# A change to a kernel

A Trainium2 kernel in raw Bass. Each change is traced through the code before it is run; then its result is given, and at the end why.

## The inputs

The reference program's inputs, by name, type and shape:

~~~text
x: float32 [16, 128, 256]
ctx_1024: float32 [16, 128, 256]
L0_attn_Wq: float32 [256, 1024]
L0_attn_Wk: float32 [256, 1024]
L0_attn_Wv: float32 [256, 1024]
L0_attn_Wg: float32 [256, 1024]
L0_attn_Wo: float32 [1024, 256]
L0_xattn_W: float32 [256, 256]
L0_ffn_gate_w: float32 [8, 256]
L0_ffn_down_w: float32 [8, 64, 256]
L0_ffn_down_b: float32 [8, 64]
L0_ffn_up_w: float32 [8, 256, 64]
L0_ffn_up_b: float32 [8, 256]
~~~

## The kernel

This version passes the check below. Parts that the changes do not touch are left out, as marked.

~~~python
from contextlib import ExitStack
import numpy as np
import concourse.bass as bass
from concourse import mybir
P = 128
F32 = mybir.dt.float32
F32R = mybir.dt.float32r
U32 = mybir.dt.uint32
ALU = mybir.AluOpType
ACT = mybir.ActivationFunctionType
AX = mybir.AxisListType.X
LN_EPS = 1e-5
# ... lines 13 to 15 left out
BLOCK = 32
OUTER = LEVELS - 1
# ... lines 18 to 20 left out
def shape_constants(sequences):
# ... lines 22 to 27 left out
    lanes = np.stack([np.arange(P) % (P // 2), np.arange(P)], axis=1).astype(np.float32)
    return ident, owned, lanes
def decoder_kernel(nc, x, ctx, ctxT, wq, wk, wv, wg, wo, xwT, gateT, expert, up_b,
                   ident_c, owned_c, lanes_c, out):
    B, T, D = x.shape
    H = wq.shape[1] // P
    KC = D // P
    GB = 4
    NG = B // GB
    N = GB * T
    U = NG * H
    E = gateT.shape[1]
    BN = expert.shape[0] // E
    TOP_K = 2
    assert T == P and D == 256 and N == 512 and E == 8 and TOP_K * BN == P and H == 8
    with ExitStack() as stack:
        def sb(name, shape, dt=F32):
            return stack.enter_context(nc.sbuf_tensor(name, shape, dt))
        def bank(name):
            return stack.enter_context(nc.psum_tensor(name, [P, 512], F32))
        def sem(name):
            return stack.enter_context(nc.semaphore(name))
# ... lines 50 to 52 left out
        wo_sb = sb("wo_sb", [P, H, D])
        xw_sb = sb("xw_sb", [P, KC, D])
        gate_sb = sb("gate_sb", [P, KC, E])
        upb_sb = sb("upb_sb", [P, D])
        ident = sb("ident", [P, P])
        N_IN = GB * BLOCK
        owned = sb("owned", [P, INNER, N_IN])
# ... lines 60 to 66 stand in the diff
        ctxT_sb = sb("ctxT_sb", [P, KC, GB, T])
        stats = sb("stats", [P, GB, 6])
        mean_var = sb("mean_var", [P, GB, 2])
        var_eps = sb("var_eps", [P, GB])
        rstd = sb("rstd", [P, GB])
        xn = sb("xn", [P, GB, D])
# ... lines 73 to 76 left out
        states = sb("states", [P, 2 * OUTER + 5, N])
# ... lines 78 to 85 left out
        x_mid = sb("x_mid", [P, GB, D])
# ... lines 87 to 90 left out
        hidden = probs
# ... lines 92 to 95 left out
        pooled = sb("pooled", [P, KC, GB])
        gated = sb("gated", [P, KC, GB, E])
        logits = sb("logits", [P, GB, E])
        gate_max = sb("gate_max", [P, GB])
        gate_exp = sb("gate_exp", [P, GB, E])
        gate_sum = sb("gate_sum", [P, GB])
        top_val = sb("top_val", [P, GB, 8])
        top_idx = sb("top_idx", [P, GB, 8], U32)
        row_idx = sb("row_idx", [P, GB], U32)
# ... lines 105 to 107 left out
        weight_e = sb("weight_e", [P, GB])
        weight_col = sb("weight_col", [P, GB])
        sel = sb("sel", [P, GB, 2 * D + 1])
# ... lines 111 to 118 left out
        AT_NEAR, AT_FAR, AT_NORM = 0, 2 * BLOCK, 6 * BLOCK
        HALF = BLOCK // 2
        ROW = 3 * HALF
        w_hi, w_split, xT_hi, xT_lo = sem("w_hi"), sem("w_split"), sem("xT_hi"), sem("xT_lo")
        wk_in, wg_in, wq_in, wv_in = (sem(n) for n in ("wk_in", "wg_in", "wq_in", "wv_in"))
        w_in, c_in, ctx_in, ctxT_in, out_free = (
            sem(n) for n in ("w_in", "c_in", "ctx_in", "ctxT_in", "out_free"))
        sel_in = (sem("sel_in0"), sem("sel_in1"))
        x_in = (sem("x_in0"), sem("x_in1"))
        ident_in, consts_set = sem("ident_in"), sem("consts_set")
        g_mm, q_mm, k_mm, v_mm, norm_mm, level_mm, o_mm, oT_mm, wo_mm, tail_mm = (
            sem(n) for n in ("g_mm", "q_mm", "k_mm", "v_mm", "norm_mm", "level_mm", "o_mm", "oT_mm", "wo_mm",
                             "tail_mm"))
        alpha_set, q_set, q_sq_set, k_set, k_sq_set, carry_set, near_out, attnT_set, oT_set = (
            sem(n) for n in ("alpha_set", "q_set", "q_sq_set", "k_set", "k_sq_set", "carry_set", "near_out",
                             "attnT_set", "oT_set"))
        decayed, span_set, kept, norm_sq_set, v_set, o_set = (
            sem(n) for n in ("decayed", "span_set", "kept", "norm_sq_set", "v_set", "o_set"))
        rk_set, rq_set, ln_stat, ln_var, ln_rstd, ln_out = (
            sem(n) for n in ("rk_set", "rq_set", "ln_stat", "ln_var", "ln_rstd", "ln_out"))
        x2T_set, probs_set, probsT_set, x3T_set, keys_set, downT_set, gelu_set, gate_exp_set = (
            sem(n) for n in ("x2T_set", "probs_set", "probsT_set", "x3T_set", "keys_set", "downT_set", "gelu_set",
                             "gate_exp_set"))
        mid_set, row_stat, max_set, rsum_set, cross_set, pooled_set, gated_set, logits_in, gate_max_set, logits_set = (
            sem(n) for n in ("mid_set", "row_stat", "max_set", "rsum_set", "cross_set", "pooled_set", "gated_set",
# ... lines 144 to 149 stand in the diff
            i, h = divmod(n, H)
            t = i - 1
            found = []
            if place == "S" and h == 3 and t >= 0:
                found = [("scores", t, 0)]
            if place == "S" and h == 4 and t >= 0:
# ... lines 156 to 158 left out
            if place == "S" and h == 0 and 2 <= i < NG:
                found = [("hid", i - 2, 0)]
# ... lines 161 to 164 left out
            if place == "B" and h == 3 and i + 1 < NG:
                found = [("xT", i + 1, 0), ("xT", i + 1, 1)]
            if place == "S" and h == 6 and t >= 0:
                found = [("gate", t, 0)]
            if place == "A" and h in (6, 7):
                found = [("keys", i, h - 6)]
            if place == "B" and h == 7 and 0 <= t < NG - 2:
                found = [("downT", t, 0), ("downT", t, 1)]
            if place == "B" and h == 0 and 2 <= i < NG:
                found = [("up", i - 2, 0), ("up", i - 2, 1)]
            return found
        def fill_order():
            order = [("xT", 0, 0), ("xT", 0, 1), ("k", 0), ("g", 0), ("q", 0), ("k", 1)]
            for n in range(U):
# ... lines 179 to 183 left out
                    order.append(("oT", n - 2))
                if n + 2 < U:
                    order.append(("k", n + 2))
                order.extend(tail_slot(n, "A"))
                if n >= 1:
                    order.append(("o", n - 1))
# ... lines 190 to 196 stand in the diff
        FILL = {name: j for j, name in enumerate(ORDER)}
        TAIL = {}
        for name in ORDER:
            if len(name) == 3:
                TAIL[name] = len(TAIL) + 1
        def freed_by(name):
            kind, n = name[0], name[1]
            if len(name) == 2:
# ... lines 205 to 210 stand in the diff
                    "hid": (gelu_set, n + 1), "up": (out_set, pair)}[kind]
        def ring_of(name):
            return ring[FILL[name] % 4]
        NORMS = [("x", 0)]
        for i in range(NG):
            NORMS.extend([("mid", i - 1)] if i > 0 else [])
            NORMS.extend([("x", i + 1)] if i + 1 < NG else [])
            NORMS.extend([("cross", i - 1)] if i > 0 else [])
        NORM_AT = {name: j for j, name in enumerate(NORMS)}
# ... lines 220 to 226 stand in the diff
        def up_home(b):
            if b == GB - 1:
                return ring_of(("up", NG - 2, 1))[:, 0:D]
            return half_bank[b // 2][0][:, D * (b % 2):D * (b % 2) + D]
        def positive(engine, s, value):
            if value > 0:
                engine.wait_ge(s, value)
        def view(tensor, start, dims):
            whole = tensor[:]
            return bass.AP(whole.tensor, whole.offset + start, [list(whole.ap[0])] + dims)
# ... lines 237 to 246 left out
        def halves(l, w, decays):
            q, k = tile_q(l), tile_k(l)
            first, second = (q + w, k) if decays else (q, k + w)
            return view(states, first, [[second - first, 2], [2 * w, N // (2 * w)], [1, w]])
# ... lines 251 to 259 left out
        def _(sp):
# ... lines 261 to 275 left out
            for dst, src, s in ((stage_k, wk, wk_in), (stage_g, wg, wg_in), (stage_q, wq, wq_in),
                                (stage_v, wv, wv_in)):
                sp.dma_start(dst.rearrange("p (c n) -> p c n", c=KC),
                             src.rearrange("(c p) n -> p c n", p=P)).then_inc(s, 16)
            for dst, src in ((owned, owned_c), (lanes, lanes_c)):
                sp.dma_start(dst[:], src).then_inc(c_in, 16)
            sp.dma_start(wo_sb[:], wo.rearrange("(h p) n -> p h n", p=P)).then_inc(w_in, 16)
            load_x(1)
            for dst, src in ((xw_sb, xwT), (gate_sb, gateT)):
                sp.dma_start(dst[:], src.rearrange("(c p) n -> p c n", p=P)).then_inc(w_in, 16)
# ... lines 286 to 288 left out
            for i in range(1, NG):
                sp.wait_ge(tail_mm, TAIL["keys", i - 1, 1])
# ... lines 291 to 297 left out
                sp.wait_ge(tail_mm, TAIL["cross", i - 1, 1])
# ... lines 299 to 302 left out
            for m in range(2):
                sp.wait_ge(out_set, 2 * NG + m)
                sp.dma_start(out[B - 2 + m], last_rows[:, 2 + m]).then_inc(out_free, 16)
            sp.wait_ge(out_free, 16 * (2 * NG + 1))
        @block.gpsimd
        def _(pool):
# ... lines 309 to 313 left out
            def ln_power(name):
                at = NORM_AT[name]
                pool.wait_ge(ln_var, at + 1)
                nc.gpsimd.tensor_tensor(rstd[:], var_eps[:], neg_half[:, 0:GB], ALU.pow).then_inc(ln_rstd, 1)
            def reciprocal_norms(m):
# ... lines 319 to 321 left out
                if m + 2 < U:
                    nc.gpsimd.tensor_tensor(rnorm[:, m % 4, GB:2 * GB], norm_sq[:, GB:2 * GB],
                                            neg_half[:, GB:2 * GB], ALU.pow).then_inc(rk_set, 1)
# ... lines 325 to 327 left out
            def fetch_experts(t, sequences, k=0):
                pool.wait_ge(idx_set, t + 1 + k)
                if t < NG - 1:
                    positive(pool, out_set, 2 * t)
                else:
                    pool.wait_ge(tail_mm, TAIL["up", t - 1, k])
                for b in sequences:
                    nc.gpsimd.indirect_dma_start(
                        sel[:, b], None, expert,
                        bass.IndirectOffsetOnAxis(ap=row_idx[:, b:b + 1], axis=0)).then_inc(sel_in[b // 2], 16)
# ... lines 338 to 359 left out
            for z, step in ((0, 1), (1, 1), (0, 2), (1, 2)):
                pool.wait_ge(half_row[z], AT_VAR if step == 1 else AT_VAR2)
# ... lines 362 to 366 left out
        def _(act):
            def alpha_out(n):
                act.wait_ge(g_mm, n + 1)
                positive(act, decayed, OUTER * (n - 1) + 2 if n > 0 else 0)
                nc.scalar.activation(alpha[:], ring_of(("g", n))[:], ACT.Sigmoid).then_inc(alpha_set, 1)
            def q_out(n):
# ... lines 373 to 375 left out
                src = ring_of(("q", n))
                nc.scalar.copy(view(states, raw_q(n), ODD_LAST), view(src, 0, NATURAL)).then_inc(q_set, 1)
                positive(act, norm_mm, n + 1 if n > 0 else 0)
                nc.scalar.activation(squares[:, 0], src[:], ACT.Square).then_inc(q_sq_set, 1)
            def k_out(n):
# ... lines 381 to 384 left out
                src = ring_of(("k", n))
                nc.scalar.copy(states[:, RAW_K + n % 3], src[:]).then_inc(k_set, 1)
                positive(act, norm_mm, n)
                nc.scalar.activation(squares[:, 1], src[:], ACT.Square).then_inc(k_sq_set, 1)
            def carry_odd_k(n):
# ... lines 390 to 394 left out
                nc.scalar.copy(view(states, tile_k(1) + 1, [[2, N // 2]]),
                               view(states, raw_k(n) + 1, [[2, N // 2]])).then_inc(carry_set, 1)
# ... lines 397 to 423 left out
            def oT_out(n):
                act.wait_ge(oT_mm, n + 1)
                nc.scalar.copy(oT_sb[:, n % 2], ring_of(("oT", n))[:]).then_inc(oT_set, 1)
            def tail_to(dst, name, s):
                act.wait_ge(tail_mm, TAIL[name])
                nc.scalar.copy(dst, ring_of(name)[:]).then_inc(s, 1)
# ... lines 430 to 432 left out
            def probs_out(t):
                act.wait_ge(max_set, t + 1)
                src = ring_of(("scores", t, 0))
                for b in range(GB):
                    last = nc.scalar.activation(probs[:, b], src[:, T * b:T * b + T], ACT.Exp,
                                                bias=neg_max[:, b:b + 1], accum_out=prob_sum[:, b:b + 1])
                last.then_inc(probs_set, 1)
            def gate_exp_out(t, of=slice(0, GB), k=0):
                act.wait_ge(logits_set, t + 1 + k)
                nc.scalar.activation(gate_exp[:, of], logits[:, of], ACT.Exp).then_inc(gate_exp_set, 1)
            def downT_out(t, z):
                tail_to(downT[:, 2 * z:2 * z + 2].rearrange("p b c n -> p (b c n)"), ("downT", t, z), downT_set)
            def gelu(t):
                act.wait_ge(tail_mm, TAIL["hid", t, 0])
                src = ring_of(("hid", t, 0))
                for b in range(GB):
                    last = nc.scalar.activation(hidden[:, b], src[:, T * b:T * b + T], ACT.Gelu,
                                                bias=sel[:, b, 2 * D:2 * D + 1])
                last.then_inc(gelu_set, 1)
            def tail_part(n, place):
                i, h = divmod(n, H)
                t = i - 1
                at = (h, place)
                if at == (0, "early") and i >= 2:
                    gelu(i - 2)
                if t >= 0:
# ... lines 459 to 468 left out
                    if at == (6, "mid"):
                        gate_exp_out(t)
                if at == (3, "end") and i + 1 < NG:
# ... lines 472 to 474 left out
                if at == (7, "end") and 0 <= t < NG - 2:
# ... lines 476 to 516 left out
                    for l in range(3, INNER):
                        carry(n + 1, l)
                tail_part(n, "end")
            t = NG - 1
            expand_blocks(U - 1)
            oT_out(U - 2)
            expand_wide(U - 1)
# ... lines 524 to 530 stand in the diff
                               half_bank[z][1][:].rearrange("p (c n) -> p c n", c=KC)).then_inc(half_out[z], 1)
            def half_probs(z):
                act.wait_ge(half_row[z], AT_NEG_MAX)
                for m in range(2):
                    b = 2 * z + m
                    last = nc.scalar.activation(probs[:, b], half_bank[z][0][:, T * m:T * m + T], ACT.Exp,
                                                bias=neg_max[:, b:b + 1], accum_out=prob_sum[:, b:b + 1])
                last.then_inc(half_out[z], 1)
            def half_probsT(z):
                act.wait_ge(half_mm[z], MM_PT)
                nc.scalar.copy(probsT[:, 2 * z:2 * z + 2],
                               half_bank[z][1][:, 0:2 * T].rearrange("p (b t) -> p b t", b=2)).then_inc(half_out[z], 1)
            def half_gelu(z):
                act.wait_ge(half_mm[z], MM_HID)
                for m in range(2):
# ... lines 546 to 564 stand in the diff
            downT_out(t, 1)
            half_gelu(1)
        @block.vector
        def _(dve):
            def wait_first(s, value):
                dve.wait_ge(s, value)
                nc.vector.memset(scratch[:], 0.0)
            def ln_variance(name, src):
                at = NORM_AT[name]
                for b in range(GB):
                    last = nc.vector.bn_stats(stats[:, b], src[:, b])
# ... lines 576 to 582 left out
                nc.vector.tensor_scalar(var_eps[:], mean_var[:, :, 1], LN_EPS, None, ALU.add).then_inc(ln_var, 1)
            def ln_normalize(name, src, read):
                dve.wait_ge(ln_rstd, NORM_AT[name] + 1)
                if read is not None:
                    dve.wait_ge(tail_mm, TAIL[read])
                for b in range(GB):
                    last = nc.vector.tensor_scalar(xn[:, b], src[:, b], mean_var[:, b, 0:1], rstd[:, b:b + 1],
                                                   ALU.subtract, ALU.mult)
                last.then_inc(ln_out, 1)
            def decay(n, l):
# ... lines 593 to 597 left out
                if l < OUTER:
# ... lines 599 to 601 left out
                    nc.vector.tensor_tensor(halves(l, w, True), halves(l - 1, w, True), by, ALU.mult).then_inc(decayed, 1)
                else:
                    for operand, at, span in ((0, T - BLOCK, 2), (1, 0, 1)):
                        src, dst = (view(states, tile_q(m) + operand * N + at, [[T, GB], [1, BLOCK]])
# ... lines 606 to 617 left out
            def span_products(n):
                m = N // 2
                odd = view(alpha, 1, [[2, m]])
                nc.vector.tensor_tensor(odd, view(alpha, 0, [[2, m]]), odd, ALU.mult).then_inc(span_set, 1)
                for l in range(2, INNER + 1):
                    m = N // 2 ** l
                    src, at, step = (alpha, 1, 2) if l == 2 else (spans, span_at(l - 1), 1)
                    dve.wait_ge(span_set, INNER * n + l - 1)
                    nc.vector.tensor_tensor(spans[:, span_at(l):span_at(l) + m], view(src, at, [[2 * step, m]]),
                                            view(src, at + step, [[2 * step, m]]), ALU.mult).then_inc(span_set, 1)
            def q_decayed(n):
                dve.wait_ge(q_set, n + 1)
                dve.wait_ge(span_set, INNER * n + 1)
                nc.vector.tensor_tensor(view(states, tile_q(1), NATURAL), view(states, raw_q(n), ODD_LAST),
                                        view(alpha, 0, NATURAL), ALU.mult).then_inc(decayed, 1)
            def keep(n, k):
# ... lines 634 to 645 left out
                to = 2 ** k if k > 0 else 0
                nc.vector.copy_predicated(view(blocks, to, natural), view(owned, k * N_IN + to, natural).bitcast(U32),
                                          view(lo_bank, at, order)).then_inc(kept, 1)
# ... lines 649 to 659 left out
            def v_scaled(n):
                pair, half = n // 2, n % 2
                dve.wait_ge(v_mm, n + 1)
                dve.wait_ge(rk_set, 2 * pair + 2)
                positive(dve, o_mm, 2 * pair - 2)
                by = view(rnorm, (2 * pair - 2) % 4 * 8 + 4 + 2 * half, [[1, 2], [8, 2], [0, P]])
                nc.vector.tensor_tensor(v_sb[:, pair % 2, 2 * half:2 * half + 2],
                                        ring_of(("v", n))[:].rearrange("p (b h v) -> p b h v", b=2, h=2), by,
                                        ALU.mult).then_inc(v_set, 1)
            def o_scaled(n):
# ... lines 670 to 672 left out
                nc.vector.tensor_tensor(o_sb[:], ring_of(("o", n))[:].rearrange("p (b v) -> p b v", b=GB),
                                        rnorm[:, (n - 1) % 4, 0:GB].unsqueeze(2).broadcast_to([P, GB, P]),
                                        ALU.mult).then_inc(o_set, 1)
            def residual(t):
                positive(dve, out_free, 16 * 2 * t)
                dve.wait_ge(x_in[t % 2], 16 * (t // 2 + 1))
                for z in range(2):
                    dve.wait_ge(wo_mm, 2 * t + z + 1)
                    nc.vector.tensor_tensor(x_mid[:, 2 * z:2 * z + 2], accs[z][:].rearrange("p (b d) -> p b d", b=2),
                                            x_buf[:, t % 2, 2 * z:2 * z + 2], ALU.add).then_inc(mid_set, 1)
                dve.wait_ge(mid_set, 2 * t + 2)
            def scores_max(t):
                dve.wait_ge(tail_mm, TAIL["scores", t, 0])
                nc.vector.tensor_reduce(row_max[:], ring_of(("scores", t, 0))[:].rearrange("p (b t) -> p b t", b=GB),
                                        AX, ALU.max).then_inc(row_stat, 1)
                dve.wait_ge(row_stat, t + 1)
                nc.vector.tensor_scalar(neg_max[:], row_max[:], -1.0, None, ALU.mult).then_inc(max_set, 1)
            def probs_rsum(t):
                dve.wait_ge(probs_set, t + 1)
                nc.vector.reciprocal(prob_rsum[:], prob_sum[:]).then_inc(rsum_set, 1)
            def cross_residual(t):
                dve.wait_ge(rsum_set, t + 1)
                for z in range(2):
                    dve.wait_ge(tail_mm, TAIL["cross", t, z])
                    src = ring_of(("cross", t, z))
                    for m in range(2):
                        b = 2 * z + m
                        ins = nc.vector.scalar_tensor_tensor(
                            out=x_mid[:, b], in0=src[:, D * m:D * m + D], scalar=prob_rsum[:, b:b + 1],
                            in1=x_mid[:, b], op0=ALU.mult, op1=ALU.add)
                    ins.then_inc(cross_set, 1)
            def xT_lower(i):
                for c in range(KC):
                    dve.wait_ge(xT_hi, KC * i + c + 1)
                    nc.vector.tensor_tensor(xnT[:, i % 2, LO, c], ring_of(("xT", i, c))[:],
                                            xnT[:, i % 2, HI, c].bitcast(F32), ALU.subtract).then_inc(xT_lo, 1)
            def pool_rows(t):
                dve.wait_ge(x3T_set, KC * (t + 1))
                nc.vector.tensor_reduce(pooled[:], rowsT[:].rearrange("p c (b t) -> p c b t", b=GB), AX,
                                        ALU.add).then_inc(pooled_set, 1)
            def gate_products(t, of=slice(0, GB)):
                count = of.stop - of.start
                positive(dve, logits_in, t)
                nc.vector.tensor_tensor(gated[:, :, of], pooled[:, :, of].unsqueeze(3).broadcast_to([P, KC, count, E]),
                                        gate_sb[:].unsqueeze(2).broadcast_to([P, KC, count, E]),
                                        ALU.mult).then_inc(gated_set, 1)
            def gate_logits(t, of=slice(0, GB), k=0):
                count = of.stop - of.start
                dve.wait_ge(tail_mm, TAIL["gate", t, k])
                nc.vector.tensor_scalar(logits[:, of].rearrange("p b e -> p (b e)"),
                                        ring_of(("gate", t, k))[:, 0:count * E], 1.0 / T, None,
                                        ALU.mult).then_inc(logits_in, 1)
                dve.wait_ge(logits_in, t + 1 + k)
                nc.vector.tensor_reduce(gate_max[:, of], logits[:, of], AX, ALU.max).then_inc(gate_max_set, 1)
                dve.wait_ge(gate_max_set, t + 1 + k)
                nc.vector.tensor_tensor(logits[:, of], logits[:, of],
                                        gate_max[:, of].unsqueeze(2).broadcast_to([P, count, E]),
                                        ALU.subtract).then_inc(logits_set, 1)
            steps = [0]
            def link(ins, plain=False):
                ins.then_inc(small, 1)
                steps[0] += 1
                (wait_first if plain else dve.wait_ge)(small, steps[0])
            def choose(t, of=slice(0, GB), k=0):
                count = of.stop - of.start
                dve.wait_ge(gate_exp_set, t + 1 + k)
                link(nc.vector.tensor_reduce(gate_sum[:, of], gate_exp[:, of], AX, ALU.add))
                link(nc.vector.reciprocal(gate_sum[:, of], gate_sum[:, of]))
                link(nc.vector.tensor_tensor(gate_exp[:, of], gate_exp[:, of],
                                             gate_sum[:, of].unsqueeze(2).broadcast_to([P, count, E]), ALU.mult), True)
                for b in range(of.start, of.stop):
                    ins = nc.vector.max(top_val[:, b], gate_exp[:, b])
                link(ins, True)
                for b in range(of.start, of.stop):
                    ins = nc.vector.max_index(top_idx[:, b], top_val[:, b], gate_exp[:, b])
                link(ins)
                for z in range(2):
                    positive(dve, sel_in[z], 16 * 2 * t)
                for j in range(TOP_K):
                    of_k = slice(BN * j, BN * j + BN)
                    ins = nc.vector.tensor_scalar(row_idx[of_k, of], top_idx[of_k, of, j], float(BN), lanes[of_k, 0:1],
                                                  ALU.mult, ALU.add)
                ins.then_inc(idx_set, 1)
            def choice_weights(t, of=slice(0, GB)):
# ... lines 757 to 763 left out
                for j in range(TOP_K):
                    of_k = slice(BN * j, BN * j + BN)
                    nc.vector.tensor_copy(weight_col[of_k, of], top_w[of_k, of, j])
                link(nc.vector.tensor_tensor(weight_k[:, of], weight_k[:, of], top_w[:, of], ALU.mult))
                nc.vector.tensor_tensor(weight_e[:, of], weight_k[:, of, 0], weight_k[:, of, 1],
                                        ALU.add).then_inc(weight_e_set, 1)
            def weigh_up(t, of=slice(0, GB)):
                for z in range(2):
                    if of.start <= 2 * z < of.stop:
                        dve.wait_ge(sel_in[z], 16 * 2 * (t + 1))
                dve.wait_ge(weight_e_set, t + 1)
                up = sel[:, of, D:2 * D]
                nc.vector.tensor_tensor(up, up, weight_col[:, of].unsqueeze(2).broadcast_to([P, of.stop - of.start, D]),
                                        ALU.mult).then_inc(up_set, 1)
            def last_residual(t, of=(0, 1)):
                for z in of:
                    dve.wait_ge(tail_mm, TAIL["up", t, z])
                    two = slice(2 * z, 2 * z + 2)
                    nc.vector.tensor_tensor(x_mid[:, two], ring_of(("up", t, z))[:].rearrange("p (b d) -> p b d", b=2),
                                            x_mid[:, two], ALU.add).then_inc(out_set, 1)
# ... lines 784 to 827 left out
            def split_weights(k):
# ... lines 829 to 831 left out
                nc.vector.tensor_tensor(parts[:, LO].rearrange("p c n -> p (c n)"), whole, upper,
                                        ALU.subtract).then_inc(w_split, 1)
# ... lines 834 to 880 left out
            def done(ins, z):
                ins.then_inc(half_row[z], 1)
            def half_sum(z, step):
# ... lines 884 to 888 left out
                else:
                    dve.wait_ge(half_row[z], AT_RSUM)
                    for m in range(2):
                        b = 2 * z + m
                        ins = nc.vector.scalar_tensor_tensor(
                            out=last_rows[:, b], in0=half_bank[z][0][:, D * m:D * m + D], scalar=prob_rsum[:, b:b + 1],
                            in1=last_rows[:, b], op0=ALU.mult, op1=ALU.add)
                    done(ins, z)
            def half_variance(z, step):
                two = slice(2 * z, 2 * z + 2)
                dve.wait_ge(half_row[z], step)
                for b in (2 * z, 2 * z + 1):
                    ins = nc.vector.bn_stats(stats[:, b], last_rows[:, b])
                done(ins, z)
                dve.wait_ge(half_row[z], step + 1)
                for b in (2 * z, 2 * z + 1):
                    ins = nc.vector.bn_aggr(mean_var[:, b], stats[:, b])
                done(ins, z)
                dve.wait_ge(half_row[z], step + 2)
                done(nc.vector.tensor_scalar(var_eps[:, two], mean_var[:, two, 1], LN_EPS, None, ALU.add), z)
            def half_xn(z, count):
                dve.wait_ge(half_rstd[z], count)
                for b in (2 * z, 2 * z + 1):
                    ins = nc.vector.tensor_scalar(xn[:, b], last_rows[:, b], mean_var[:, b, 0:1], rstd[:, b:b + 1],
                                                  ALU.subtract, ALU.mult)
                done(ins, z)
            def half_max(z):
                two = slice(2 * z, 2 * z + 2)
                dve.wait_ge(half_mm[z], MM_SCORES)
                scores = half_bank[z][0][:, 0:2 * T].rearrange("p (b t) -> p b t", b=2)
                done(nc.vector.tensor_reduce(row_max[:, two], scores, AX, ALU.max), z)
                dve.wait_ge(half_row[z], AT_MAX)
                done(nc.vector.tensor_scalar(neg_max[:, two], row_max[:, two], -1.0, None, ALU.mult), z)
            def half_rsum(z):
# ... lines 923 to 932 stand in the diff
                nc.vector.tensor_tensor(last_rows[:, two], half_bank[0][0][:].rearrange("p (b d) -> p b d", b=2),
                                        last_rows[:, two], ALU.add).then_inc(out_set, 1)
                for m in range(2):
                    dve.wait_ge(half_mm[1], MM_UP + m)
                    nc.vector.tensor_tensor(last_rows[:, 2 + m], up_home(2 + m), last_rows[:, 2 + m],
                                            ALU.add).then_inc(out_set, 1)
            t = NG - 1
            pair = (slice(0, 2), slice(2, 4))
# ... lines 941 to 946 left out
            half_max(0)
            half_max(1)
            half_rsum(0)
            half_sum(0, AT_SUM2)
            half_variance(0, AT_SUM2)
            half_rsum(1)
# ... lines 953 to 970 stand in the diff
            weigh_up(t, pair[1])
            half_last()
        @block.tensor
        def _(pe):
            mm = nc.tensor.matmul
            PARTS = ((HI, HI), (HI, LO), (LO, HI))
            filled = [0]
            def fill(name):
                j = filled[0]
                assert ORDER[j] == name
                filled[0] += 1
                if j >= 4:
                    s, value = freed_by(ORDER[j - 4])
                    pe.wait_ge(s, value)
                return ring[j % 4]
            def project(w, name):
                n = name[1]
                i, h = divmod(n, H)
                dst = fill(name)
                if h == 0:
                    pe.wait_ge(xT_lo, KC * (i + 1))
                for c in range(KC):
                    for k, (a, b) in enumerate(PARTS):
                        last = mm(dst[:], w[:, a, c, P * h:P * h + P], xnT[:, i % 2, b, c],
                                  start=(c == 0 and k == 0), stop=(c == KC - 1 and k == 2))
                return last
            def project_v(n):
                i, h = divmod(n, H)
                pair, half = h // 2, h % 2
                dst = fill(("v", n))
# ... lines 1001 to 1008 left out
            def block_products(left, right, queries, at, row, columns):
                for b in range(GB):
                    for r in range(T // BLOCK):
                        start = T * b + BLOCK * r
                        to = at + b * row
# ... lines 1014 to 1056 left out
            def norms(m):
# ... lines 1058 to 1062 left out
                for a in range(2):
                    if (a == 0 and m < -1) or (a == 1 and m + 2 >= U):
                        continue
                    for b in range(GB):
                        for r in range(T // BLOCK):
                            at, to = T * b + BLOCK * r, AT_NORM + GB * a + b
# ... lines 1069 to 1071 left out
            def attend(n):
                dst = fill(("o", n))
# ... lines 1074 to 1080 left out
            def attend_transposed(n):
                dst = fill(("oT", n))
# ... lines 1083 to 1086 left out
            def output_projection(n):
# ... lines 1088 to 1093 left out
                for b in range(GB):
# ... lines 1095 to 1097 left out
                    if h == H - 1 and m == 1:
                        last.then_inc(wo_mm if i < NG - 1 else half_mm[z], 1)
            def transposed(name):
                dst = fill(name)
# ... lines 1102 to 1105 left out
            def scores(t):
                dst = fill(("scores", t, 0))
# ... lines 1108 to 1114 left out
            def probs_transposed(t):
                dst = fill(("probsT", t, 0))
# ... lines 1117 to 1120 left out
            def cross(t, z):
                dst = fill(("cross", t, z))
# ... lines 1123 to 1128 left out
            def gate(t, of=slice(0, GB), k=0):
                dst = fill(("gate", t, k))
                pe.wait_ge(gated_set, t + 1 + k)
                count = of.stop - of.start
                for c in range(KC):
                    last = mm(dst[:, 0:count * E], ones[:].broadcast_to([P, P]),
                              gated[:, c, of].rearrange("p b e -> p (b e)"), start=(c == 0), stop=(c == KC - 1))
                return last
            def cross_keys(i, j):
                dst = fill(("keys", i, j))
                pe.wait_ge(ctxT_in, 16 * KC * (i + 1))
                for c in range(KC):
                    last = mm(dst[:], xw_sb[:, c, P * j:P * j + P], ctxT_sb[:, c].rearrange("p b t -> p (b t)"),
                              start=(c == 0), stop=(c == KC - 1))
                return last
            def down_transposed(t, z):
                dst = fill(("downT", t, z))
                pe.wait_ge(sel_in[z], 16 * 2 * (t + 1))
                for m in range(2):
                    for c in range(KC):
                        to = (KC * m + c) * P
                        last = nc.tensor.transpose(dst[:, to:to + P], sel[:, 2 * z + m, P * c:P * c + P], ident[:])
                return last
            def hidden_units(t):
                dst = fill(("hid", t, 0))
                pe.wait_ge(downT_set, 2 * (t + 1))
                for b in range(GB):
                    for c in range(KC):
                        last = mm(dst[:, T * b:T * b + T], downT[:, b, c], rowsT[:, c, T * b:T * b + T],
                                  start=(c == 0), stop=(c == KC - 1))
                return last
            def up_projection(t, z):
                dst = fill(("up", t, z))
                pe.wait_ge(gelu_set, t + 1)
                pe.wait_ge(up_set, t + 1)
                for m in range(2):
                    b = 2 * z + m
                    to = dst[:, D * m:D * m + D]
                    mm(to, weight_e[:, b:b + 1].broadcast_to([P, P]), upb_sb[:], start=True, stop=False)
                    last = mm(to, hidden[:, b], sel[:, b, D:2 * D], start=False, stop=True)
                return last
            def tail_part(n, place):
                for name in tail_slot(n, place):
                    kind, t, k = name
                    if kind in ("x2T", "xT", "x3T"):
                        pe.wait_ge(ln_out, NORM_AT[{"x2T": "mid", "xT": "x", "x3T": "cross"}[kind], t] + 1)
                        last = transposed(name)
                    elif kind == "scores":
                        last = scores(t)
                    elif kind == "probsT":
                        last = probs_transposed(t)
                    elif kind == "cross":
                        last = cross(t, k)
                    elif kind == "gate":
                        last = gate(t)
                    elif kind == "keys":
                        last = cross_keys(t, k)
                    elif kind == "downT":
                        last = down_transposed(t, k)
                    elif kind == "hid":
                        last = hidden_units(t)
                    else:
                        last = up_projection(t, k)
                    last.then_inc(tail_mm, 1)
# ... lines 1193 to 1195 left out
            for c in range(KC):
                transposed(("xT", 0, c)).then_inc(tail_mm, 1)
# ... lines 1198 to 1234 left out
            for z in range(2):
                down_transposed(t - 1, z).then_inc(tail_mm, 1)
            attend_transposed(U - 1)
            output_projection(U - 1)
            def half_transposed(z, step):
                pe.wait_ge(half_row[z], AT_XN if step == MM_X2T else AT_XN2)
                for c in range(KC):
                    for m in range(2):
                        to = 2 * T * c + T * m
                        last = nc.tensor.transpose(half_bank[z][1][:, to:to + T], xn[:, 2 * z + m, P * c:P * c + P],
                                                   ident[:])
                last.then_inc(half_mm[z], 1)
            def half_scores(z):
                pe.wait_ge(half_out[z], TO_X2T)
                for m in range(2):
                    b = 2 * z + m
                    for c in range(KC):
                        last = mm(half_bank[z][0][:, T * m:T * m + T], lastT[:, c, T * b:T * b + T], projT[:, c, b],
                                  start=(c == 0), stop=(c == KC - 1))
                last.then_inc(half_mm[z], 1)
            def half_probsT(z):
                pe.wait_ge(half_out[z], TO_PROBS)
                for m in range(2):
                    last = nc.tensor.transpose(half_bank[z][1][:, T * m:T * m + T], probs[:, 2 * z + m], ident[:])
                last.then_inc(half_mm[z], 1)
            def half_context(z):
                pe.wait_ge(half_out[z], TO_PT)
                for m in range(2):
# ... lines 1263 to 1270 stand in the diff
            half_scores(1)
            half_probsT(0)
# ... lines 1273 to 1285 stand in the diff
                for m in range(2):
                    b = 2 * z + m
                    if b == GB - 1:
                        pe.wait_ge(out_set, 2 * t)
                    mm(up_home(b), weight_e[:, b:b + 1].broadcast_to([P, P]), upb_sb[:],
                       start=(m == 0 or b == GB - 1), stop=False)
            def half_hidden(z):
                pe.wait_ge(downT_set, 2 * t + 1 + z)
                pe.wait_ge(half_out[z], TO_X3T)
                for m in range(2):
                    b = 2 * z + m
                    for c in range(KC):
                        last = mm(half_bank[z][1][:, T * m:T * m + T], downT[:, b, c], lastT[:, c, T * b:T * b + T],
                                  start=(c == 0), stop=(c == KC - 1))
                last.then_inc(half_mm[z], 1)
            def half_up(z):
                pe.wait_ge(up_set, t + 1 + z)
                for m in range(2):
                    b = 2 * z + m
                    pe.wait_ge(half_out[z], TO_GELU + m)
                    mm(up_home(b), hidden[:, b], sel[:, b, D:2 * D],
                       start=False, stop=(m == 1 or z == 1)).then_inc(half_mm[z], 1)
            down_transposed(t, 0).then_inc(tail_mm, 1)
# ... lines 1309 to 1311 left out
            down_transposed(t, 1).then_inc(tail_mm, 1)
# ... lines 1313 to 1315 left out
def kernel(x, ctx_1024, L0_attn_Wq, L0_attn_Wk, L0_attn_Wv, L0_attn_Wg, L0_attn_Wo, L0_xattn_W,
# ... lines 1317 to 1319 left out
    E, BN, D = L0_ffn_down_w.shape
    ident, owned, lanes = shape_constants(4)
# ... lines 1322 to 1342 left out
~~~

## The check

Each version is built for the chip and then run in the instruction-level simulator with its race detector on. The run must end, and the outputs must be finite and agree with the reference within bounds. A version can fail by a data race, a semaphore race, a deadlock, NaN or inf, wrong values, a read of memory that it has not written, or a refusal by the build. The simulator fills memory that was never written with NaN and refuses most reads of bytes that still belong to an earlier tile.

## Change 1, to the kernel above

~~~diff
--- before.py
+++ after.py
@@ -60,7 +60,7 @@
         lanes = sb("lanes", [P, 2])
         ones = sb("ones", [P, 1])
         scratch = sb("scratch", [P, 1])
-        warm = sb("warm", [P, 5])
+        warm = sb("warm", [P, 6])
         neg_half = sb("neg_half", [P, 8])
         x_buf = sb("x_buf", [P, 2, GB, D])
         ctx_sb = sb("ctx_sb", [P, GB, D])
@@ -144,6 +144,7 @@
                              "logits_in", "gate_max_set", "logits_set"))
         small, idx_set, weight_e_set, up_set, out_set = (
             sem(n) for n in ("small", "idx_set", "weight_e_set", "up_set", "out_set"))
+        pool_mm = sem("pool_mm")
         half_mm, half_out, half_row, half_rstd = (
             (sem(n + "0"), sem(n + "1")) for n in ("half_mm", "half_out", "half_row", "half_rstd"))
         def tail_slot(n, place):
@@ -190,7 +191,7 @@
                 order.extend(tail_slot(n, "B"))
             t = NG - 1
             order.extend([("oT", U - 2), ("o", U - 1), ("downT", t - 1, 0), ("downT", t - 1, 1), ("oT", U - 1),
-                          ("hid", t - 1, 0), ("up", t - 1, 0), ("gate", t, 0), ("up", t - 1, 1), ("gate", t, 1),
+                          ("hid", t - 1, 0), ("up", t - 1, 0), ("gate", t, 0), ("gate", t, 1), ("up", t - 1, 1),
                           ("downT", t, 0), ("downT", t, 1)])
             return order
         ORDER = fill_order()
@@ -205,6 +206,8 @@
                 return {"g": (alpha_set, n + 1), "q": (q_sq_set, n + 1), "k": (k_sq_set, n + 1), "v": (v_set, n + 1),
                         "o": (o_set, n + 1), "oT": (oT_set, n + 1)}[kind]
             pair = 2 * n + name[2] + 1
+            if kind == "gate" and n == NG - 1:
+                return idx_set, n + 1 + name[2]
             return {"xT": (xT_lo, pair), "x2T": (x2T_set, pair), "scores": (probs_set, n + 1),
                     "probsT": (probsT_set, n + 1), "cross": (cross_set, pair), "x3T": (x3T_set, pair),
                     "gate": (logits_in, n + 1 + name[2]), "keys": (keys_set, pair), "downT": (downT_set, pair),
@@ -220,7 +223,7 @@
         (MM_WO, MM_X2T, MM_SCORES, MM_PT, MM_AV, MM_X3T, MM_HID, MM_UP) = range(1, 9)
         (TO_X2T, TO_PROBS, TO_PT, TO_X3T, TO_GELU) = range(1, 6)
         (AT_MID, AT_STATS, AT_MEAN, AT_VAR, AT_XN, AT_MAX, AT_NEG_MAX, AT_RSUM,
-         AT_SUM2, AT_STATS2, AT_MEAN2, AT_VAR2, AT_XN2, AT_POOLED) = range(1, 15)
+         AT_SUM2, AT_STATS2, AT_MEAN2, AT_VAR2, AT_XN2) = range(1, 14)
         half_bank = ((acc0, lo_bank), (acc1, hi_bank))
         last_rows = x_buf[:, (NG - 1) % 2]
         lastT = states[:, 0:KC]
@@ -524,7 +527,6 @@
             downT_out(t - 1, 0)
             oT_out(U - 1)
             downT_out(t - 1, 1)
-            nc.scalar.activation(warm[:, 1:2], neg_half[:, 0:1], ACT.Exp)
             def half_rows(z, step):
                 act.wait_ge(half_mm[z], MM_X2T if step == TO_X2T else MM_X3T)
                 nc.scalar.copy(lastT[:, :, 2 * T * z:2 * T * z + 2 * T],
@@ -546,19 +548,19 @@
                     b = 2 * z + m
                     nc.scalar.activation(hidden[:, b], half_bank[z][1][:, T * m:T * m + T], ACT.Gelu,
                                          bias=sel[:, b, 2 * D:2 * D + 1]).then_inc(half_out[z], 1)
+            nc.scalar.activation(warm[:, 5:6], neg_half[:, 0:1], ACT.Gelu)
+            gelu(t - 1)
             half_rows(0, TO_X2T)
+            nc.scalar.activation(warm[:, 1:2], neg_half[:, 0:1], ACT.Exp)
             half_rows(1, TO_X2T)
             half_probs(0)
             half_probsT(0)
             half_probs(1)
             half_probsT(1)
-            nc.scalar.activation(warm[:, 2:3], neg_half[:, 0:1], ACT.Gelu)
-            gelu(t - 1)
             half_rows(0, TO_X3T)
-            nc.scalar.activation(warm[:, 3:4], neg_half[:, 0:1], ACT.Exp)
             half_rows(1, TO_X3T)
-            for z in range(2):
-                gate_exp_out(t, slice(2 * z, 2 * z + 2), z)
+            act.wait_ge(logits_set, t + 1)
+            nc.scalar.activation(gate_exp[:], logits[:], ACT.Exp, scale=1.0 / T).then_inc(gate_exp_set, 1)
             nc.scalar.activation(warm[:, 4:5], neg_half[:, 0:1], ACT.Gelu)
             downT_out(t, 0)
             half_gelu(0)
@@ -923,10 +925,38 @@
                 two = slice(2 * z, 2 * z + 2)
                 dve.wait_ge(half_out[z], TO_PROBS)
                 done(nc.vector.reciprocal(prob_rsum[:, two], prob_sum[:, two]), z)
-            def half_pooled(z):
-                dve.wait_ge(half_out[z], TO_X3T)
-                src = lastT[:, :, 2 * T * z:2 * T * z + 2 * T].rearrange("p c (b t) -> p c b t", b=2)
-                done(nc.vector.tensor_reduce(pooled[:, :, 2 * z:2 * z + 2], src, AX, ALU.add), z)
+            def half_gated(z):
+                of = pair[z]
+                dve.wait_ge(pool_mm, z + 1)
+                nc.vector.tensor_tensor(gated[:, :, of],
+                                        view(ring_of(("gate", t, z)), 0, [[2, KC], [1, 2], [0, E]]),
+                                        gate_sb[:].unsqueeze(2).broadcast_to([P, KC, 2, E]),
+                                        ALU.mult).then_inc(gated_set, 1)
+            def half_choose(z):
+                dve.wait_ge(tail_mm, TAIL["gate", t, z])
+                sums = ring_of(("gate", t, z))
+                for m in range(2):
+                    ins = nc.vector.max(top_val[:, 2 * z + m], sums[:, E * (m + 1):E * (m + 2)])
+                link(ins, True)
+                for m in range(2):
+                    ins = nc.vector.max_index(top_idx[:, 2 * z + m], top_val[:, 2 * z + m],
+                                              sums[:, E * (m + 1):E * (m + 2)])
+                link(ins)
+                dve.wait_ge(sel_in[z], 16 * 2 * t)
+                for j in range(TOP_K):
+                    of_k = slice(BN * j, BN * j + BN)
+                    ins = nc.vector.tensor_scalar(row_idx[of_k, pair[z]], top_idx[of_k, pair[z], j], float(BN),
+                                                  lanes[of_k, 0:1], ALU.mult, ALU.add)
+                ins.then_inc(idx_set, 1)
+            def choice_probs():
+                nc.vector.tensor_tensor(logits[:], top_val[:], top_val[:, :, 0:1].broadcast_to([P, GB, E]),
+                                        ALU.subtract).then_inc(logits_set, 1)
+                last_residual(t - 1, (0,))
+                dve.wait_ge(gate_exp_set, t + 1)
+                link(nc.vector.tensor_reduce(gate_sum[:], gate_exp[:], AX, ALU.add))
+                link(nc.vector.reciprocal(gate_sum[:], gate_sum[:]))
+                link(nc.vector.tensor_tensor(top_val[:], gate_exp[:],
+                                             gate_sum[:].unsqueeze(2).broadcast_to([P, GB, E]), ALU.mult))
             def half_last():
                 dve.wait_ge(half_mm[0], MM_UP + 1)
                 two = slice(0, 2)
@@ -953,18 +983,12 @@
             half_sum(1, AT_SUM2)
             half_xn(0, 2)
             half_variance(1, AT_SUM2)
+            half_gated(0)
             half_xn(1, 2)
-            half_pooled(0)
-            dve.wait_ge(half_row[0], AT_POOLED)
-            gate_products(t, pair[0])
-            last_residual(t - 1, (0,))
-            half_pooled(1)
-            gate_logits(t, pair[0], 0)
-            dve.wait_ge(half_row[1], AT_POOLED)
-            gate_products(t, pair[1])
-            choose(t, pair[0], 0)
-            gate_logits(t, pair[1], 1)
-            choose(t, pair[1], 1)
+            half_choose(0)
+            half_gated(1)
+            half_choose(1)
+            choice_probs()
             choice_weights(t)
             weigh_up(t, pair[0])
             last_residual(t - 1, (1,))
@@ -1263,8 +1287,25 @@
                     b = 2 * z + m
                     last = mm(half_bank[z][0][:, D * m:D * m + D], probsT[:, b], ctx_sb[:, b], start=True, stop=True)
                 last.then_inc(half_mm[z], 1)
+            def half_pooled(z):
+                dst = fill(("gate", t, z))
+                pe.wait_ge(half_row[z], AT_XN2)
+                for c in range(KC):
+                    for m in range(2):
+                        last = mm(dst[:, 2 * c + m:2 * c + m + 1], xn[:, 2 * z + m, P * c:P * c + P], ones[:],
+                                  start=(c == 0 and m == 0), stop=(c == KC - 1 and m == 1))
+                last.then_inc(pool_mm, 1)
+            def half_gate(z):
+                dst = ring_of(("gate", t, z))
+                pe.wait_ge(gated_set, t + 1 + z)
+                for c in range(KC):
+                    last = mm(dst[:, E:3 * E], ones[:].broadcast_to([P, P]),
+                              gated[:, c, 2 * z:2 * z + 2].rearrange("p b e -> p (b e)"),
+                              start=(c == 0), stop=(c == KC - 1))
+                return last
             pe.wait_ge(ctx_in, 16 * NG)
             pe.wait_ge(keys_set, KC * NG)
+            hidden_units(t - 1).then_inc(tail_mm, 1)
             half_transposed(0, MM_X2T)
             half_scores(0)
             half_transposed(1, MM_X2T)
@@ -1273,13 +1314,12 @@
             half_context(0)
             half_probsT(1)
             half_context(1)
-            hidden_units(t - 1).then_inc(tail_mm, 1)
-            half_transposed(0, MM_X3T)
             up_projection(t - 1, 0).then_inc(tail_mm, 1)
-            half_transposed(1, MM_X3T)
-            gate(t, slice(0, 2), 0).then_inc(tail_mm, 1)
+            for z in range(2):
+                half_pooled(z)
+                half_transposed(z, MM_X3T)
+                half_gate(z).then_inc(tail_mm, 1)
             up_projection(t - 1, 1).then_inc(tail_mm, 1)
-            gate(t, slice(2, 4), 1).then_inc(tail_mm, 1)
             def half_bias(z):
                 pe.wait_ge(weight_e_set, t + 1)
                 pe.wait_ge(half_row[z], AT_SUM2)
~~~

### Trace

1. The diff, in order:
- `warm` goes from 5 to 6 columns (4 bytes per partition more).
- New semaphore `pool_mm`.
- `ORDER`: `("gate", t, 1)` now comes before `("up", t - 1, 1)`.
- `freed_by`: the last tile's gate banks are freed by `idx_set` at n+1+k.
- `AT_POOLED` is dropped.
- ACT: `gelu(t - 1)` moves ahead of `half_rows(0, TO_X2T)` and both `half_probs`; warm-ups move; one `gate_exp` over all four sequences, scaled by 1/T.
- DVE: `half_gated`, `half_choose` and `choice_probs` replace pooling, logits and choosing. They touch, among others, `gated`, the gate banks, `top_val`, `top_idx`, `row_idx` and `logits`.
- PE: `half_pooled` and `half_gate` are added; `hidden_units(t - 1)` moves to the front, while `up_projection(t - 1, ...)` stays after `half_context(1)`.

2. Ring slots. Let hid(t-1) stand at index h. Then o(U-1) is h-4, downT(t-1,0) h-3, downT(t-1,1) h-2, oT(U-1) h-1, up(t-1,0) h+1, gate0 h+2, gate1 h+3, up(t-1,1) h+4, downT(t,0) h+5, downT(t,1) h+6. The PE calls fill in that order: hid, up0, gate0, gate1, up1, downT0, downT1. The `tail_mm` increments follow the same order, so the assertion in `fill` and the `TAIL` numbers agree.

3. What each fill waits for: hid for `o_set` U; up0 for `downT_set` 2t-1; gate0 for `downT_set` 2t; gate1 for `oT_set` U; up1 for `gelu_set` t; downT(t,0) for `out_set` 2t-1; downT(t,1) for `idx_set` t+1. Is gate0's bank still read after `idx_set` t+1? Its readers are `half_gated(0)`, `max` and `max_index`, and all three precede that increment on DVE, with `link(ins)` between. `choice_probs` does not read gate0's bank. Nothing is left over.

4. `half_pooled(z)`: `xn[:, b, P*c:P*c+P]` against `ones[:]` gives [128, 1], a sum over tokens, in column 2c+m. Does the single `start` at c=0, m=0 spoil columns 1 to 3? The Trainium skill's PSUM page says that the first matmul clears the bits of the whole bank and that later matmuls overwrite where a bit is clear. Each column is written once, so the four values stand.

5. `half_gate(z)` writes columns 8 to 23 with `start=(c == 0)`. The clear removes bits, not data. It waits for `gated_set` t+1+z. Earlier tiles give t increments and `half_gated(0)` gives t+1, so DVE has finished reading that bank before PE writes it again. The bank collision is closed by `pe.wait_ge(gated_set, t + 1 + z)`.

6. `half_gated` loses `positive(dve, logits_in, t)`. Could it overwrite `gated` while gate(t-1) reads it? DVE already waited for `TAIL["gate", t-1, 0]` in `gate_logits(t-1)`, and `pool_mm` is incremented by a later PE matmul. Ordered. Operands: the PSUM view [[2,2],[1,2],[0,8]] has shape [P,2,2,8], matching `gate_sb` broadcast and the output; only one tensor input is in PSUM.

7. `half_choose`: `max` over `sums[:, 8:16]` and `[:, 16:24]`, eight values each, one PSUM input. Raw sums rank as their softmax does. `row_idx` columns of z wait for `sel_in[z]` at 32t, whose DMAs read those columns. `choice_probs` subtracts the top sum, ACT exponentiates with 1/T, and dividing by the sum gives the sorted softmax into `top_val`. `logits_set` and `gate_exp_set` both reach t+1, as waited for.

8. Deadlock? half_xn(0,2) lets half_pooled(0) run, then half_gated(0), half_gate(0) and half_choose(0). half_xn(1,2) on DVE stands before half_choose(0), so half_pooled(1) proceeds. `last_residual(t-1, (0,))` needs up0, issued on PE before the loop. `last_residual(t-1, (1,))` needs up1, which needs gelu(t-1), `up_set` and gate work. Expert fetch k waits for `TAIL["up", t-1, k]`, both issued before downT(t,0). No cycle in the printed lines; lines 1309 to 1315 are left out.

9. The early gelu: hidden_units(t-1) needs `downT_set` 2t, which ACT gives in `downT_out(t - 1, 1)` just before. ACT then waits for `TAIL["hid", t-1, 0]`. So the matmul side is ordered.

10. What does gelu(t-1) write, and does it survive until it is read? It writes `hidden[:, b]` for b = 0 to 3, and the kernel says `hidden = probs`. They are one buffer. The next ACT work after `half_rows` is `half_probs(0)`, which writes `probs[:, 0]` and `probs[:, 1]` with Exp, then `half_probs(1)`, which writes `probs[:, 2]` and `probs[:, 3]`. Its only wait is `act.wait_ge(half_row[z], AT_NEG_MAX)`; nothing waits for up(t-1).

11. When are the gelu values read? `up_projection(t - 1, z)` does `mm(to, hidden[:, b], sel[:, b, D:2 * D], ...)`. PE order is hidden_units(t-1), half_transposed(0), half_scores(0), half_transposed(1), half_scores(1), half_probsT(0), half_context(0), half_probsT(1), half_context(1), then up(t-1,0). half_probsT(z) waits for `half_out[z]` at `TO_PROBS`, which `half_probs(z)` gives. So PE has already waited for both halves' Exp writes when it reaches up(t-1,0). Before the change gelu(t-1) followed the last `half_probsT` on ACT, and the buffer's two uses did not overlap.

12. Is it a race instead? The overwrite by `half_probs` waits for `half_row[z]` at `AT_NEG_MAX`, which follows gelu through the `half_out` increment of `half_rows`, PE's `half_scores` and DVE's `half_max`, and the read on PE follows the `half_out` waits. Later `half_gelu` writes wait for `MM_HID`, a PE matmul after up(t-1,1). Every access is ordered, so each schedule reads the same wrong bytes: exp(score - max) of the last tile's cross attention, in place of gelu activations of tile t-1. They lie in (0, 1], so they are finite, and nothing is unwritten. No NaN arises.

13. Consequence: `last_residual(t-1, ...)` adds these products into `x_mid`, so the outputs of tile NG-2's four sequences carry attention exponentials, laid out tokens by keys, multiplied with expert up rows. That is a large error, not rounding.

14. Remaining places: 13 `AT_` names match range(1, 14); `warm[:, 5:6]` is in range; `logits_in` no longer reaches t+1 but its last-tile waiter in `freed_by` moved to `idx_set`.

15. Weighing: steps 2 to 9 leave ordering and operands intact. The overwritten `hidden` buffer is certain on every schedule and shows only in the numbers. The forecast is finite wrong values in the next-to-last tile's output.

Verdict before the run: it gives wrong values (chance of passing: 4 in 100).

### Result

The version failed with a data race.

~~~text
RaceCondition: Single-core race (core 0)
WRITE(weight_e) without proper synchronization with prior op READ(weight_e) which is PE instruction #5703, but this WRITE is only synchronized with PE instructions through #5702.
Prior Instruction I-11769 :  PE Matmult wait:S[up_set]>=3 out=[dt.float32@ring3_set:[[512, 128], [1, 256]]] in=[dt.float32@upb_sb_set:[[256, 128], [1, 256]], dt.float32@weight_e_set+2:[[4, 128], [0, 128]]] start_tensor_calc=True stop_tensor_calc=False tile_size=(128, 128) tile_position=(0, 0) 
Current Instruction I-4925 : DVE TensorTensor wait:S[small]>=42 out=[dt.float32@weight_e_set:[[4, 128], [1, 4]]] in=[dt.float32@weight_k_set:[[8, 128], [2, 4]], dt.float32@weight_k_set+1:[[8, 128], [2, 4]]] op=AluOpType.add  update:S[weight_e_set]++1
~~~

## Trying a fix

The message: DVE writes all four columns of `weight_e`, ordered only after PE #5702, while PE #5703 reads `weight_e` from column 2. With `up_set` at 3 this is the bias matmul of `up_projection(t - 1, 1)`. The write belongs to `choice_weights(t)`. The change put `("gate", t, 1)` before `("up", t - 1, 1)`, so the gate count DVE waits for no longer covers that read. DVE needs `TAIL["up", t - 1, 1]` before choosing weights; this keeps the new order. Step 6's reuse reasoning was never applied to `weight_e`. Reuse also fails as step 10 finds: `half_probs` overwrites `hidden` before `up_projection(t - 1, z)`. `ctxT_sb` has had its last keys matmul by then, so its first half can hold that tile's gelu values, keeping gelu early.

~~~diff
--- before.py
+++ after.py
@@ -90,4 +90,5 @@
         probsT = sb("probsT", [P, GB, T])
         hidden = probs
+        early_hidden = ctxT_sb[:, 0]
         row_max = sb("row_max", [P, GB])
         neg_max = sb("neg_max", [P, GB])
@@ -450,5 +451,6 @@
                 src = ring_of(("hid", t, 0))
                 for b in range(GB):
-                    last = nc.scalar.activation(hidden[:, b], src[:, T * b:T * b + T], ACT.Gelu,
+                    last = nc.scalar.activation((early_hidden if t == NG - 2 else hidden)[:, b],
+                                                src[:, T * b:T * b + T], ACT.Gelu,
                                                 bias=sel[:, b, 2 * D:2 * D + 1])
                 last.then_inc(gelu_set, 1)
@@ -990,4 +992,5 @@
             half_choose(1)
             choice_probs()
+            dve.wait_ge(tail_mm, TAIL["up", t - 1, 1])
             choice_weights(t)
             weigh_up(t, pair[0])
@@ -1190,5 +1193,6 @@
                     to = dst[:, D * m:D * m + D]
                     mm(to, weight_e[:, b:b + 1].broadcast_to([P, P]), upb_sb[:], start=True, stop=False)
-                    last = mm(to, hidden[:, b], sel[:, b, D:2 * D], start=False, stop=True)
+                    last = mm(to, (early_hidden if t == NG - 2 else hidden)[:, b], sel[:, b, D:2 * D],
+                              start=False, stop=True)
                 return last
             def tail_part(n, place):
~~~

The wait covers both up(t-1,1) bias reads. It makes no cycle: that projection needs `gelu_set`, `up_set` and gate work DVE has already served. The gelu store follows `TAIL["hid", t - 1, 0]`, hence all keys reads on PE, and takes no new space. The main risks are a left-out late use or alias of `ctxT_sb`, or another reuse hidden behind the first race; both look unlikely. Chance of passing: 85 in 100.

The patched version passed the check.

The run confirms the two mends together; neither was tested alone, so it does not show that the overwritten `hidden` would have failed, and the patched version was not run on a chip. The patch cures the race and keeps the early gelu and the new gate order. It gives up an overlap: all of `choice_weights(t)` now waits for up(t-1,1), though by the printed lines only its `weight_e` write needs to. Moving `last_residual(t - 1, (1,))` above it would serve too.

## Why change 1 failed

The rule that decides the case is the message's: a write needs proper synchronization that covers another engine's earlier read. In the passing kernel `gate_logits(t, pair[1], 1)` waited for a gate that PE issued after up(t-1,1), and the Trainium skill's TensorE page says that matmuls complete in program order. The skill's architecture page calls unsynchronised access to one memory a real hazard, so a chip is exposed; the DVE chain is long, so corruption would likely be rare (not run).

The trace in hindsight. Step 8 quoted `last_residual(t-1, (1,))` only for deadlock and never asked what its late place leaves unordered. Step 2 saw the new order but checked only `fill` and `TAIL` consistency. No step visited `weight_e`. Step 15's "Steps 2 to 9 leave ordering and operands intact" is therefore false. Setting `choice_weights(t)` above `last_residual(t - 1, (1,))` beside `mm(to, weight_e[:, b:b + 1]...)` would have shown it.

Steps 10 to 13 stand by the code, though no run tested them alone. The patched version lacks that fault, since tile NG - 2 has `early_hidden`. Step 15 ranked it first, yet the detector stops at the race, before any output is compared.

To carry over. When a change swaps two entries in PE's issue order, list each wait on the entry that moved earlier, and check which reads and writes of the other entry it used to cover, against every later access that conflicts with them and has no other wait to order it.
